# A change to a kernel

A Trainium2 kernel in raw Bass. Each change is traced through the code before it is run; then its result is given, and at the end why.

## The inputs

From the reference program:

~~~python
kernel_name = 'mk_decoder_postln_d2_seqx_r4_03a850'
~~~

The reference program's inputs, by name, type and shape:

~~~text
x: float32 [4, 512, 256]
ctx_1024: float32 [4, 512, 256]
mask_SxS2_ik0: int32 [512, 512]
L0_attn_Wq: float32 [256, 256]
L0_attn_Wk: float32 [256, 128]
L0_attn_Wv: float32 [256, 128]
L0_attn_memory: float32 [128, 128]
L0_attn_memory_norm: float32 [128]
L0_attn_memory_weight: float32 [1]
L0_xattn_Wq: float32 [256, 256]
L0_xattn_bq: float32 [256]
L0_xattn_Wk: float32 [256, 256]
L0_xattn_bk: float32 [256]
L0_xattn_Wv: float32 [256, 256]
L0_xattn_bv: float32 [256]
L0_xattn_Wo: float32 [256, 256]
L0_xattn_bo: float32 [256]
L0_ffn_router_w1: float32 [256, 128]
L0_ffn_router_w2: float32 [128, 16]
L0_ffn_w1: float32 [16, 256, 512]
L0_ffn_w2: float32 [16, 256, 512]
L0_ffn_w3: float32 [16, 512, 256]
L1_attn_time_decay: float32 [256, 1]
L1_attn_time_first: float32 [256, 1]
L1_attn_time_mix: float32 [1, 1, 256]
L1_attn_Wk: float32 [256, 256]
L1_attn_Wv: float32 [256, 256]
L1_attn_Wr: float32 [256, 256]
L1_attn_Wo: float32 [256, 256]
L1_xattn_Wq: float32 [256, 256]
L1_xattn_bq: float32 [256]
L1_xattn_Wk: float32 [256, 256]
L1_xattn_bk: float32 [256]
L1_xattn_Wv: float32 [256, 256]
L1_xattn_bv: float32 [256]
L1_xattn_Wo: float32 [256, 256]
L1_xattn_bo: float32 [256]
L1_ffn_gate_w: float32 [8, 256]
L1_ffn_gate_up_w: float32 [8, 2048, 256]
L1_ffn_down_w: float32 [8, 256, 1024]
~~~

## The kernel

This version passes the check below. Parts that the changes do not touch are left out, as marked.

~~~python
import math
from contextlib import ExitStack
import numpy as np
import concourse.bass as bass
from concourse import mybir
from concourse.alu_op_type import AluOpType as ALU
FP32 = mybir.dt.float32
F32R = mybir.dt.float32r
BF16 = mybir.dt.bfloat16
I32 = mybir.dt.int32
U32 = mybir.dt.uint32
ACT = mybir.ActivationFunctionType
AX = mybir.AxisListType
P = 128
B, S, D = 4, 512, 256
# ... lines 16 to 19 left out
NH, HD = 16, 16
GH = 4
NG = NH // GH
UNITS = NG * SC
AUG = 96
# ... lines 25 to 33 left out
        sem = lambda n: ctx.enter_context(nc.semaphore(f"{name}_{n}"))
# ... lines 35 to 115 left out
                                last = nc.tensor.matmul(ps[:, V_BANK + sc, 0:vf], x_sb[:, par, k, sc * P:(sc + 1) * P],
                                                        wv_sb[:, k], start=(k == 0), stop=(k == KC - 1))
                            last.then_inc(v_projected, 1)
        @block.scalar
        def _(act):
            act.sem_inc(hi_done, START)
            act.wait_ge(weights_loaded, 16 * n_weights)
            with act.Fori(0, B // 2) as pairs:
                pair = pairs * 2
                for par in range(2):
                    b = pair + par
                    act.wait_ge(stored[par], START + pair * (16 * mcs))
                    for m in range(mcs):
                        if rope:
                            act.wait_ge(rotated, b * mcs + m + 1)
                            nc.scalar.activation(hi[:, par, m], full[:, m], ACT.Copy).then_inc(hi_done, 1)
                        else:
                            act.wait_ge(projected, b * mcs + m + 1)
                            nc.scalar.activation(hi[:, par, m], ps[:, m], ACT.Identity,
                                                 bias=bias_sb[:, m:m + 1] if bias is not None else 0.0).then_inc(hi_done, 1)
        @block.vector
        def _(dve):
            dve.sem_inc(lo_done, START)
            dve.sem_inc(v_done, START)
            dve.wait_ge(weights_loaded, 16 * n_weights)
            with dve.Fori(0, B // 2) as pairs:
                pair = pairs * 2
                for par in range(2):
                    b = pair + par
                    dve.wait_ge(stored[par], START + pair * (16 * mcs))
                    for m in range(mcs):
                        i = b * mcs + m
                        dve.wait_ge(projected, i + 1)
                        if rope:
                            nc.vector.scalar_tensor_tensor(rot_a[:, m], ps[:, m], bias_sb[:, m:m + 1], cos_sb[:],
                                                           op0=ALU.add, op1=ALU.mult).then_inc(halves, 1)
                            nc.vector.scalar_tensor_tensor(rot_b[:, m], ps[:, mcs + m], bsw_sb[:, m:m + 1], sin_sb[:],
                                                           op0=ALU.add, op1=ALU.mult).then_inc(halves, 1)
                            dve.wait_ge(halves, i * 2 + 2)
                            dve.wait_ge(hi_done, START + b * mcs)
                            nc.vector.tensor_tensor(full[:, m], rot_a[:, m], rot_b[:, m], op=ALU.add).then_inc(rotated, 1)
                    for m in range(mcs):
                        i = b * mcs + m
                        dve.wait_ge(hi_done, START + i + 1)
                        if rope:
                            dve.wait_ge(rotated, i + 1)
                            nc.vector.tensor_tensor(lo[:, par, m], full[:, m], hi[:, par, m].bitcast(FP32),
                                                    op=ALU.subtract).then_inc(lo_done, 1)
                        elif bias is not None:
                            nc.vector.scalar_tensor_tensor(lo[:, par, m], ps[:, m], bias_sb[:, m:m + 1],
                                                           hi[:, par, m].bitcast(FP32),
                                                           op0=ALU.add, op1=ALU.subtract).then_inc(lo_done, 1)
                        else:
                            nc.vector.tensor_tensor(lo[:, par, m], ps[:, m], hi[:, par, m].bitcast(FP32),
                                                    op=ALU.subtract).then_inc(lo_done, 1)
                    if v:
                        for sc in range(SC):
                            dve.wait_ge(v_projected, b * SC + sc + 1)
                            tile = v_sb[:, bass.ds(b * SC + sc, 1), :].rearrange("p a f -> p (a f)")
                            if v_bias is not None:
                                nc.vector.tensor_tensor(tile, ps[:, V_BANK + sc, 0:vf], vb_sb[:], op=ALU.add).then_inc(v_done, 1)
                            else:
                                nc.vector.tensor_copy(tile, ps[:, V_BANK + sc, 0:vf]).then_inc(v_done, 1)
def attention_stage(nc, name, q_parts, k_parts, v_sb, attended, rep, ident, masks=None):
    KG = GH // rep
    G = B * NG
    with ExitStack() as ctx:
        sb = lambda n, shape, dt=FP32: ctx.enter_context(nc.sbuf_tensor(f"{name}_{n}", shape, dt))
        sem = lambda n: ctx.enter_context(nc.semaphore(f"{name}_{n}"))
        q4 = sb("q4", [P, NH, S], F32R)
        k4 = sb("k4", [P, NH // rep, S], F32R)
        probs = sb("probs", [P, SC, GH, S])
        values = sb("values", [P, SC, NH, 32])
        out_t = sb("out_t", [P, NG, S])
        shift = sb("shift", [P, 2, GH * SC])
        aug = sb("aug", [GH * SC, 2, 2, P], F32R)
        sums = sb("sums", [P, SC, NH])
        ps = ctx.enter_context(nc.psum_tensor(f"{name}_ps", [P, 8, 512], FP32))
        MAX_BANK, OUT_BANK, TURN_BANK = 4, 6, 7
        heads_loaded = [sem(f"heads_loaded{g}") for g in range(NG)]
# ... lines 196 to 201 stand in the diff
        block = ctx.enter_context(nc.Block())
# ... lines 203 to 209 stand in the diff
                                 q_parts[part, g * GH * HD:(g + 1) * GH * HD, bass.ds(b * S, S)]
                                 .rearrange("(h d) t -> d h t", d=HD)).then_inc(heads_loaded[g], 16)
                for r, part in enumerate((0, 0, 1)):
                    sp.dma_start(k4[r * HD:(r + 1) * HD, g * KG:(g + 1) * KG].bitcast(FP32),
                                 k_parts[part, g * KG * HD:(g + 1) * KG * HD, bass.ds(b * S, S)]
                                 .rearrange("(h d) t -> d h t", d=HD)).then_inc(heads_loaded[g], 16)
            def load_aug(index, slot, par):
                sp.wait_ge(aug_done, 2 * index + 2)
# ... lines 218 to 224 stand in the diff
                for g in range(NG):
                    load_aug(b * NG + g + 1, (g + 1) % NG, (g + 1) % 2)
                    sp.wait_ge(scores_ready, b * (2 * UNITS) + 2 * SC * (g + 1))
                    load_heads(b + 1, g)
            for g in range(NG - 1):
# ... lines 230 to 237 stand in the diff
                for r in range(rep):
                    last = nc.gpsimd.tensor_copy(
                        values[:, :, g * GH + r:(g + 1) * GH:rep, 0:HD],
                        v_sb[:, bass.ds(b * SC, SC), g * KG * HD:(g + 1) * KG * HD]
                        .rearrange("p c (h d) -> p c h d", d=HD))
                last.then_inc(values_ready, 1)
            for g in range(NG):
                spread(0, g)
            with pool.Fori(1, B) as b:
                for g in range(NG):
                    pool.wait_ge(probs_used, (b - 1) * UNITS + (PROBS_CREDIT + SC * (g + 1)))
                    spread(b, g)
        @block.tensor
        def _(pe):
            pe.sem_inc(out_turned, START)
            pe.sem_inc(probs_used, PROBS_CREDIT)
            pe.wait_ge(slots_ready, 5)
            def max_scores(b, index, slot, h, sc):
                if h == 0 and sc == 0:
                    pe.wait_ge(heads_loaded[slot], b * 96 + 96)
                m = h * SC + sc
                pe.wait_ge(max_done, index * (GH * SC) + m + 1)
                bank = MAX_BANK + sc % 2
                last = nc.tensor.matmul(ps[:, bank], q4[0:AUG, slot * GH + h, sc * P:(sc + 1) * P],
                                        k4[0:AUG, (slot * GH + h) // rep], start=True, stop=masks is None)
                if masks:
                    last = nc.tensor.matmul(ps[:, bank], masks[2][:], masks[0][:, sc], start=False, stop=True)
                last.then_inc(max_scores_ready, 1)
            def turn_shift(index, par, b=0):
                pe.wait_ge(normed, START + b * SC)
                pe.wait_ge(max_done, index * (GH * SC) + (GH * SC + BANK_CREDIT))
                pe.wait_ge(aug_done, index * 2)
                nc.tensor.transpose(ps[0:GH * SC, TURN_BANK, 0:P], shift[:, par], ident[:]).then_inc(shift_turned, 1)
            def scores(b, g, tc, pair):
                n = b * UNITS + g * SC + tc
                if tc == 0 and pair == 0:
                    pe.wait_ge(aug_loaded, b * (32 * NG) + 32 * (g + 1))
                pe.wait_ge(exp_done, n * 2 + pair + 1)
                for j in range(2):
                    h = g * GH + 2 * pair + j
                    last = nc.tensor.matmul(ps[:, 2 * pair + j], k4[0:AUG + 2, h // rep, tc * P:(tc + 1) * P],
                                            q4[0:AUG + 2, h], start=True, stop=masks is None)
                    if masks:
                        last = nc.tensor.matmul(ps[:, 2 * pair + j], masks[2][:], masks[1][:, tc],
                                                start=False, stop=True)
                last.then_inc(scores_ready, 1)
            def weigh(b, g, tc):
                n = b * UNITS + g * SC + tc
                if tc == 0:
                    pe.wait_ge(values_ready, b * NG + g + 1)
                    pe.wait_ge(out_copied, START + b * NG + g)
                    if g == 0:
                        pe.wait_ge(normed, START + b * SC)
                pe.wait_ge(exp_done, n * 2 + 2 + BANK_CREDIT)
                for h in range(GH):
                    last = nc.tensor.matmul(ps[32 * h:32 * h + 32, OUT_BANK], values[:, tc, g * GH + h],
                                            probs[:, tc, h], start=(tc == 0), stop=(tc == SC - 1))
                last.then_inc(probs_used, 1)
            def turn_out(b, last):
                pe.wait_ge(out_copied, START + b * NG + NG)
                pe.wait_ge(aug_done, 2 * G if last else b * (2 * NG) + 2 * (NG + 1))
                for sc in range(SC):
                    pe.wait_ge(normed, START + b * SC + max(sc - 1, 0))
                    for g in range(NG):
                        last = nc.tensor.transpose(ps[:, TURN_BANK - sc % 2, g * P:(g + 1) * P],
                                                   out_t[:, g, sc * P:(sc + 1) * P], ident[:])
                    last.then_inc(out_turned, 1)
            def batch(b, last):
                for g in range(NG):
                    for tc in range(SC):
                        ahead = not (last and g >= NG - 2)
                        later = lambda sc: max_scores(b + (g + 2) // NG, b * NG + g + 2, (g + 2) % NG, tc, sc)
                        if ahead:
                            later(0)
                        scores(b, g, tc, 0)
                        if ahead:
                            later(1)
                        if tc == 0 and not (last and g == NG - 1):
                            turn_shift(b * NG + g + 1, (g + 1) % 2, b)
                        scores(b, g, tc, 1)
                        if ahead:
                            later(2)
                        if g or tc:
                            weigh(b, (g * SC + tc - 1) // SC, (tc - 1) % SC)
                        if ahead:
                            later(3)
                weigh(b, NG - 1, SC - 1)
                turn_out(b, last)
            for index in range(2):
                for h in range(GH):
                    for sc in range(SC):
                        max_scores(0, index, index, h, sc)
                if index == 0:
                    turn_shift(0, 0)
            with pe.Fori(0, B - 1) as b:
                batch(b, False)
            batch(B - 1, True)
        def copy_out(act, b, g):
            act.wait_ge(probs_used, b * UNITS + (SC * (g + 1) + PROBS_CREDIT))
            act.wait_ge(out_turned, START + b * SC)
            nc.scalar.activation(out_t[:, g], ps[:, OUT_BANK], ACT.Copy).then_inc(out_copied, 1)
        @block.scalar
        def _(act):
            act.sem_inc(exp_done, BANK_CREDIT)
            act.sem_inc(out_copied, START)
            with act.Fori(0, B) as b:
                for g in range(NG):
                    for tc in range(SC):
                        n = b * UNITS + g * SC + tc
                        act.wait_ge(probs_used, n + 1)
                        for pair in range(2):
                            act.wait_ge(scores_ready, n * 2 + pair + 1)
                            nc.scalar.activation(probs[:, tc, 2 * pair:2 * pair + 2], ps[:, 2 * pair:2 * pair + 2],
                                                 ACT.Exp, scale=HD ** -0.5).then_inc(exp_done, 1)
                        if tc == 0 and g > 0:
                            copy_out(act, b, g - 1)
                copy_out(act, b, NG - 1)
# ... lines 355 to 364 stand in the diff
                    m = h * SC + sc
                    dve.wait_ge(max_scores_ready, index * (GH * SC) + m + 1)
                    nc.vector.tensor_reduce(shift[:, par, m:m + 1], ps[:, MAX_BANK + sc % 2], axis=AX.X,
                                            op=ALU.max, negate=True).then_inc(max_done, 1)
            def split_shift(index, par):
                rows = ps[0:GH * SC, TURN_BANK, 0:P]
                dve.wait_ge(shift_turned, index + 1)
                nc.vector.tensor_copy(aug[:, par, 0], rows).then_inc(aug_done, 1)
                dve.wait_ge(aug_done, index * 2 + 1)
                nc.vector.tensor_tensor(aug[:, par, 1], rows, aug[:, par, 0].bitcast(FP32),
                                        op=ALU.subtract).then_inc(aug_done, 1)
            def normalise(b):
                for sc in range(SC):
                    turned = ps[:, TURN_BANK - sc % 2].rearrange("p (h c) -> p h c", c=32)
                    dve.wait_ge(out_turned, START + b * SC + sc + 1)
                    nc.vector.reciprocal(sums[:, sc], turned[:, :, HD]).then_inc(sums_done, 1)
                    dve.wait_ge(sums_done, b * SC + sc + 1)
                    nc.vector.tensor_tensor(
                        attended[:, bass.ds(b * SC + sc, 1), :].rearrange("p a (h d) -> p (a h) d", d=HD),
                        turned[:, :, 0:HD], sums[:, sc].unsqueeze(2).to_broadcast([P, NH, HD]),
                        op=ALU.mult).then_inc(normed, 1)
            def batch(b, last):
                for g in range(NG):
                    for tc in range(SC):
                        if not (last and g >= NG - 2):
                            maxima(b * NG + g + 2, g % 2, tc)
                        if tc == 0 and not (last and g == NG - 1):
                            split_shift(b * NG + g + 1, (g + 1) % 2)
                normalise(b)
            for index in range(2):
                for h in range(GH):
                    maxima(index, index, h)
                if index == 0:
                    split_shift(0, 0)
            with dve.Fori(0, B - 1) as b:
                batch(b, False)
            batch(B - 1, True)
def memory_stage(nc, name, q_parts, x, memory, memory_norm, mem_w):
    with ExitStack() as ctx:
        sb = lambda n, shape, dt=FP32: ctx.enter_context(nc.sbuf_tensor(f"{name}_{n}", shape, dt))
        sem = lambda n: ctx.enter_context(nc.semaphore(f"{name}_{n}"))
        q_sb = sb("q", [P, 2, 2, KC, S])
        mem_sb = sb("mem", [P, P + 1])
        q, low, positive, sigma = (sb(n, [P, KC, S]) for n in ("sum", "low", "positive", "sigma"))
        weight = sb("weight", [P, SC, KC])
        ps = ctx.enter_context(nc.psum_tensor(f"{name}_ps", [P, SC, 2, 256], FP32))
        loaded, mem_loaded = [sem("loaded0"), sem("loaded1")], sem("mem_loaded")
        q_done, low_done, exp_done, positive_done, sigma_done = (
            sem(n) for n in ("q_done", "low_done", "exp_done", "positive_done", "sigma_done"))
        retrieved, steps, added = sem("retrieved"), sem("steps"), sem("added")
        block = ctx.enter_context(nc.Block())
        @block.sync
        def _(sp):
            sp.dma_start(mem_sb[:, 0:P], memory).then_inc(mem_loaded, 16)
            sp.dma_start(mem_sb[:, P:P + 1], memory_norm.rearrange("(p a) -> p a", a=1)).then_inc(mem_loaded, 16)
            for b in range(B):
                if b >= 2:
                    sp.wait_ge(q_done, b - 1)
                for part in range(2):
                    sp.dma_start(q_sb[:, b % 2, part], q_parts[part, :, b * S:(b + 1) * S]
                                 .rearrange("(k p) t -> p k t", p=P)).then_inc(loaded[b % 2], 16)
        @block.gpsimd
        def _(pool):
            with pool.Fori(0, B // 2) as pairs:
                pair = pairs * 2
                for par in range(2):
                    pool.wait_ge(loaded[par], pair * 16 + 32)
                    pool.wait_ge(positive_done, START + pair + par)
                    pool.wait_ge(low_done, START + pair + par)
                    nc.gpsimd.tensor_tensor(q[:], q_sb[:, par, 0], q_sb[:, par, 1], op=ALU.add).then_inc(q_done, 1)
        @block.scalar
        def _(act):
            act.sem_inc(positive_done, START)
            with act.Fori(0, B) as b:
                act.wait_ge(q_done, b + 1)
                act.wait_ge(sigma_done, START + b)
                nc.scalar.activation(positive[:], q[:], ACT.Relu).then_inc(positive_done, 1)
                act.wait_ge(low_done, START + b + 1)
                nc.scalar.activation(low[:], low[:], ACT.Exp).then_inc(exp_done, 1)
        @block.vector
# ... lines 445 to 484 left out
        sem = lambda n: ctx.enter_context(nc.semaphore(f"{name}_{n}"))
# ... lines 486 to 516 left out
        sem = lambda n: ctx.enter_context(nc.semaphore(f"{name}_{n}"))
# ... lines 518 to 672 left out
        sem = lambda n: ctx.enter_context(nc.semaphore(f"{name}_{n}"))
# ... lines 674 to 716 left out
        sem = lambda n: ctx.enter_context(nc.semaphore(f"{name}_{n}"))
# ... lines 718 to 774 left out
        sem = lambda n: ctx.enter_context(nc.semaphore(f"{name}_{n}"))
# ... lines 776 to 835 left out
        sem = lambda n: ctx.enter_context(nc.semaphore(f"{name}_{n}"))
# ... lines 837 to 913 left out
        sem = lambda n: ctx.enter_context(nc.semaphore(f"{name}_{n}"))
# ... lines 915 to 1025 left out
        sem = lambda n: ctx.enter_context(nc.semaphore(f"{name}_{n}"))
        x_sb = sb("x", [P, 2, KC, S + 1])
        mixed, before = sb("mixed", [P, 2, KC, S]), sb("before", [P, KC, S])
# ... lines 1029 to 1175 left out
        sem = lambda n: ctx.enter_context(nc.semaphore(f"{name}_{n}"))
# ... lines 1177 to 1239 left out
        sem = lambda n: ctx.enter_context(nc.semaphore(f"{name}_{n}"))
# ... lines 1241 to 1420 left out
        one = sb("one", [P, 1])
# ... lines 1422 to 1462 left out
        sem = lambda n: ctx.enter_context(nc.semaphore(f"start_{n}"))
# ... lines 1464 to 1542 left out
~~~

## The check

Each version is built for the chip and then run in the instruction-level simulator with its race detector on. The run must end, and the outputs must be finite and agree with the reference within bounds. A version can fail by a data race, a semaphore race, a deadlock, NaN or inf, wrong values, a read of memory that it has not written, or a refusal by the build. The simulator fills memory that was never written with NaN and refuses most reads of bytes that still belong to an earlier tile.

## Change 1, to the kernel above

~~~diff
--- before.py
+++ after.py
@@ -196,6 +196,7 @@
         slots_ready, aug_loaded = sem("slots_ready"), sem("aug_loaded")
         scores_ready, exp_done = sem("scores_ready"), sem("exp_done")
         max_scores_ready, max_done = sem("max_scores_ready"), sem("max_done")
+        first_zeroed, rest_zeroed = sem("first_zeroed"), sem("rest_zeroed")
         shift_turned, aug_done, values_ready = sem("shift_turned"), sem("aug_done"), sem("values_ready")
         probs_used, out_copied, out_turned = sem("probs_used"), sem("out_copied"), sem("out_turned")
         sums_done, normed = sem("sums_done"), sem("normed")
@@ -203,7 +204,6 @@
         BANK_CREDIT, PROBS_CREDIT = 2, SC
         @block.sync
         def _(sp):
-            sp.wait_ge(slots_ready, 3)
             def load_heads(b, g):
                 for r, part in enumerate((0, 1, 0)):
                     sp.dma_start(q4[r * HD:(r + 1) * HD, g * GH:(g + 1) * GH].bitcast(FP32),
@@ -218,7 +218,10 @@
                 for part in range(2):
                     sp.dma_start(q4[AUG + part:AUG + part + 1, slot * GH:(slot + 1) * GH].bitcast(FP32),
                                  aug[:, par, part].bitcast(FP32)).then_inc(aug_loaded, 16)
-            for g in range(NG):
+            sp.wait_ge(first_zeroed, 2)
+            load_heads(0, 0)
+            sp.wait_ge(rest_zeroed, 2)
+            for g in range(1, NG):
                 load_heads(0, g)
             load_aug(0, 0, 0)
             with sp.Fori(0, B - 1) as b:
@@ -230,8 +233,13 @@
                 load_aug((B - 1) * NG + g + 1, g + 1, (g + 1) % 2)
         @block.gpsimd
         def _(pool):
+            nc.gpsimd.memset(q4[:, GH:].bitcast(FP32), 0.0).then_inc(rest_zeroed, 1)
+            nc.gpsimd.memset(k4[:, KG:].bitcast(FP32), 0.0).then_inc(rest_zeroed, 1)
             nc.gpsimd.memset(values[:], 0.0).then_inc(slots_ready, 1)
+            pool.wait_ge(rest_zeroed, 2)
             pool.wait_ge(slots_ready, 3)
+            nc.gpsimd.memset(k4[AUG:AUG + 2, KG:].bitcast(FP32), 1.0).then_inc(slots_ready, 1)
+            pool.wait_ge(slots_ready, 4)
             nc.gpsimd.memset(values[:, :, :, HD:HD + 1], 1.0).then_inc(slots_ready, 1)
             pool.wait_ge(slots_ready, 5)
             def spread(b, g):
@@ -355,10 +363,10 @@
         @block.vector
         def _(dve):
             dve.sem_inc(normed, START)
-            nc.vector.memset(q4[:].bitcast(FP32), 0.0).then_inc(slots_ready, 1)
-            nc.vector.memset(k4[:].bitcast(FP32), 0.0).then_inc(slots_ready, 1)
-            dve.wait_ge(slots_ready, 3)
-            nc.vector.memset(k4[AUG:AUG + 2].bitcast(FP32), 1.0).then_inc(slots_ready, 1)
+            nc.vector.memset(q4[:, 0:GH].bitcast(FP32), 0.0).then_inc(first_zeroed, 1)
+            nc.vector.memset(k4[:, 0:KG].bitcast(FP32), 0.0).then_inc(first_zeroed, 1)
+            dve.wait_ge(first_zeroed, 2)
+            nc.vector.memset(k4[AUG:AUG + 2, 0:KG].bitcast(FP32), 1.0).then_inc(slots_ready, 2)
             dve.sem_inc(max_done, BANK_CREDIT)
             def maxima(index, par, h):
                 for sc in range(SC):
~~~

### Trace

1. The diff, hunk by hunk.
 - Hunk 1 adds semaphores `first_zeroed` and `rest_zeroed` to `attention_stage`.
 - Hunk 2 drops the SP wait `sp.wait_ge(slots_ready, 3)`.
 - Hunk 3 replaces the first head loads: wait `first_zeroed` 2, `load_heads(0, 0)`, wait `rest_zeroed` 2, then groups 1 to NG-1.
 - Hunk 4 gives Pool the zeroing of `q4[:, GH:]` and `k4[:, KG:]`, two new waits, and the ones in `k4[AUG:AUG + 2, KG:]`.
 - Hunk 5 shrinks the DVE memsets to `q4[:, 0:GH]`, `k4[:, 0:KG]`, `k4[AUG:AUG + 2, 0:KG]`; the last raises `slots_ready` by 2.

2. Shapes. NH = 16, GH = 4, so NG = 4. `q4` is [128, 16, 512]: DVE takes heads 0..3, Pool heads 4..15. `k4` has 16/rep heads and KG = 4/rep: with rep = 1, DVE takes 0..3 and Pool 4..15; with rep = 4, DVE takes 0 and Pool 1..3. The halves meet without overlap and leave nothing out. For the ones, partitions 96 and 97 are covered by the same two ranges. Every byte formerly zeroed or set is still written, once per value.

3. `slots_ready` by hand. Increments: Pool values memset +1, DVE ones +2, Pool `k4` ones +1, Pool values ones +1. The total is 5, matching `pe.wait_ge(slots_ready, 5)` and the Pool wait on 5. Can the wait on 3 be met by the wrong increments? Before Pool passes it, only the +1 and the +2 can have arrived: 1 or 2 are too small, 3 needs both. The wait on 4 has a single possible fourth increment, Pool's own `k4` ones, and the wait on 5 a single fifth, the values ones. Each threshold therefore names one fixed set of finished instructions.

4. Deadlock. DVE: two memsets, wait `first_zeroed` 2 (both its own), ones. Nothing there depends on Pool or SP. Pool: three memsets, wait `rest_zeroed` 2 (both its own), wait `slots_ready` 3 (its own 1 and DVE's 2), then its ones. SP waits only on these two counts before loading. PE waits 5, then `heads_loaded`. The order of dependence is DVE, Pool, PE with no edge back, so the startup proceeds.

5. Zero before ones, on the same bytes. DVE: `dve.wait_ge(first_zeroed, 2)` stands between `k4[:, 0:KG]` and the ones. Pool: `pool.wait_ge(rest_zeroed, 2)` stands between `k4[:, KG:]` and its ones. For values, the ones in column HD come after the wait on 3, which contains the Pool +1 from the full memset. The Trainium skill's GPSIMD page warns that consecutive Pool instructions are no barrier between the cores; here completion semaphores are waited on in both cases.

6. The first loads. `load_heads(0, 0)` writes `q4` rows 0..47, heads 0..3, and `k4` rows 0..47, heads 0..KG-1. Are both ranges zeroed first? Both lie in DVE's ranges, and `first_zeroed` reaches 2 only after both. Does it touch DVE's ones, still perhaps running? Those lie in partitions 96 and 97, the loads in 0..47: disjoint. Groups 1, 2, 3 write heads 4..15 of `q4` and KG onward of `k4`, after `rest_zeroed` 2 covering both Pool memsets. Pool's ones on rows 96..97 may run beside them, again on other partitions.

7. `load_aug`. It writes `q4[96:98]` for slot 0 first; slot 0 was zeroed by DVE and SP has already waited on `first_zeroed`. Slots 1 to 3 follow later on SP, after the `rest_zeroed` wait. Its own wait on `aug_done` is untouched. No late zero can overwrite an aug row.

8. What did the removed SP wait also guard? `slots_ready` 3 included the values memset, but SP touches only `q4`, `k4` and `aug` in the printed lines. `values` is written by `spread` on Pool after `pool.wait_ge(slots_ready, 5)` and read by PE after `values_ready`. Nothing on SP loses cover. The removed DVE wait on 3 likewise ordered its ones after its own zeros, now done by `first_zeroed`.

9. PE reads. First trip, `max_scores(0, 0, 0, 0, 0)` reads `q4[0:96, 0]` and `k4[0:96, 0]`: rows 0..47 from loads (`heads_loaded[0]` at 96 = 6 DMAs of 16) and rows 48..95 zeros. Index 1 uses heads 4..7, zeroed by Pool. `slots_ready` 5 follows Pool's wait on 3, which contains DVE's ones, and those follow DVE's zeros; it also follows Pool's `rest_zeroed` wait. In `scores`, rows 96..97 of `k4` for the last group, heads NH/rep-KG onward, are Pool's ones, contained in the count of 4. In the last batch the same static ones remain, since `load_heads` never writes above row 47.

10. Legality. GpSimd memsets act on SBUF only, fp32 views of the F32R tensors as DVE used; the start partitions are 0 and 96. GpSimd gets no PSUM operand. Two more semaphores bring the stage to about twenty by the visible count. Open point: `.then_inc(slots_ready, 2)` on a compute instruction. The Trainium skill's overview says compute semaphores increment by 1; whether 2 is refused for an engine instruction is not stated as a build check. The printed lines show larger constants only on sequencer `sem_inc`. This leaves a small risk of refusal.

11. Concurrent DVE and Pool memsets write disjoint columns of the same partitions. Port sharing is a matter of time, not of values.

12. Weighing. The riskiest new access is the early `load_heads(0, 0)` while Pool still zeros other heads; `sp.wait_ge(first_zeroed, 2)` together with the disjoint head ranges closes it. The second is Pool's ones in `k4`, closed by `rest_zeroed` and by PE's wait on 5. No fault follows from the printed lines; the increment by 2 is the only residual doubt. The forecast is a pass.

Verdict before the run: it passes the check (chance of passing: 91 in 100).

### Result

The version passed the check.

## Why change 1 passed

A near version failed with a data race:

~~~text
RaceCondition: Serialization hazard (Pool instruction with Q7 core 6 writing SBUF partitions 96-111 then Pool instruction with Q7 core 0 writing SBUF partitions 96-111): the earlier instruction is Pool instruction #16 and engine Pool is only synchronized with Pool instructions through #15 when the current instruction issues; two Q7 cores both reading, or both writing, the same 16 SBUF partitions at the same time can corrupt data and hang the Pool engine (seen on trn2 hardware). Make the Pool engine wait for the earlier instruction's completion before it issues the current one.
Earlier instruction:
[cut]
~~~

From that version to this one:

~~~diff
--- before.py
+++ after.py
@@ -238,4 +238,5 @@
             nc.gpsimd.memset(values[:], 0.0).then_inc(slots_ready, 1)
             pool.wait_ge(rest_zeroed, 2)
+            pool.wait_ge(slots_ready, 3)
             nc.gpsimd.memset(k4[AUG:AUG + 2, KG:].bitcast(FP32), 1.0).then_inc(slots_ready, 1)
             pool.wait_ge(slots_ready, 4)
~~~

The most fragile place is Pool's `memset(k4[AUG:AUG + 2, KG:].bitcast(FP32), 1.0)`. Its operand starts at partition 96, so by the settled core counting Q7 core 0 writes partitions 96 and 97. The preceding `memset(values[:], 0.0)` starts at partition 0, so core 6 writes 96 to 111. The tensors differ, yet two cores write the same 16 partitions.

`pool.wait_ge(rest_zeroed, 2)` covers only the `q4` and `k4` memsets. The added `pool.wait_ge(slots_ready, 3)` covers `values`: before it passes, only `values` (+1) and DVE's ones (+2) can raise the count, so 3 needs both.

The near version lacks just this line. Its message has core 6, then core 0, both writing partitions 96-111, with Pool synchronized only through #15 and #16 outstanding. Likely #16 is the `values` memset and #15 the `k4` zeroing; the message's printed part names no tensor.

The rule comes from the message: Pool must wait for the earlier instruction's completion before issuing. The next pair, `k4` ones on core 0 and the `values` ones on core 6, is separated by `pool.wait_ge(slots_ready, 4)`.

On a chip. No chip run of this version is shown, and a pass in the simulator leaves that open.

The trace in hindsight. The forecast was right, but the trace missed the decisive hazard. Step 3 did show that the wait on 3 includes the `values` memset, which is the needed fact; it was used only for counting and, in step 5, for the zeros before the ones in `values`.

Step 5 applied the Pool warning to zeros before ones "on the same bytes", and so never paired `values` with the `k4` ones. Step 12 is false in "closed by `rest_zeroed` and by PE's wait on 5": `rest_zeroed` 2 covers two memsets out of the three before the ones, and PE's wait orders nothing on Pool. The closing line is `pool.wait_ge(slots_ready, 3)`.

The result settles step 10's doubt: `.then_inc(slots_ready, 2)` builds and runs here. Step 10 is false in that the printed lines show larger constants "only on sequencer `sem_inc`": the DMAs carry `.then_inc(heads_loaded[g], 16)` and `.then_inc(aug_loaded, 16)`. The recounted `slots_ready` total, 1 + 2 + 1 + 1 = 5, stands.

To carry over. When a change adds a Pool instruction whose operand starts at a different partition from its neighbours, recount the Q7 cores from each start and check that a Pool wait or an explicit drain covers every earlier instruction where a different core and the new one's core are both reading, or both writing, the same 16 partitions, even where the tensors differ.
